# A change to a kernel

A Trainium2 kernel in raw Bass. Each change is traced through the code before it is run; then its result is given, and at the end why.

## The inputs

From the reference program:

~~~python
kernel_name = 'mk_gnn_preln_d4_gnn_r32_9aa2c1'
~~~

The reference program's inputs, by name, type and shape:

~~~text
x: float32 [3125, 256]
src: int32 [50000]
dst: int32 [50000]
edge_attr_5: float32 [50000, 5]
edge_weight: float32 [50000]
L0_gnn_edge_rep: float32 [6250, 256]
L0_gnn_W1: float32 [512, 256]
L0_gnn_g1: float32 [256]
L0_gnn_b1: float32 [256]
L0_gnn_W2a: float32 [256, 512]
L0_gnn_g2a: float32 [512]
L0_gnn_b2a: float32 [512]
L0_gnn_W2b: float32 [512, 256]
L0_gnn_g2b: float32 [256]
L0_gnn_b2b: float32 [256]
L0_gnn_epsilon: float32 []
L1_gnn_lin0_w: float32 [256, 256]
L1_gnn_lin0_b: float32 [256]
L1_gnn_conv_w: float32 [3, 256, 256]
L2_gnn_weight: float32 [256, 256]
L2_gnn_attn_l: float32 [4, 64]
L2_gnn_attn_r: float32 [4, 64]
L3_gnn_W1: float32 [256, 256]
L3_gnn_b1: float32 [256]
L3_gnn_W2: float32 [256, 256]
L3_gnn_b2: float32 [256]
L3_gnn_wa1: float32 [256]
L3_gnn_ba1: float32 [1]
L3_gnn_wa2: float32 [256]
L3_gnn_ba2: float32 [1]
~~~

## The kernel

This version passes the check below. Parts that the changes do not touch are left out, as marked.

~~~python
from contextlib import ExitStack
import concourse.bass as bass
from concourse import mybir
ALU = mybir.AluOpType
ACT = mybir.ActivationFunctionType
F32 = mybir.dt.float32
F32R = mybir.dt.float32r
BF16 = mybir.dt.bfloat16
F16 = mybir.dt.float16
U8 = mybir.dt.uint8
I32 = mybir.dt.int32
AX_X = mybir.AxisListType.X
P = 128
N = 3125
E = 50000
H = 256
NT = -(-N // P)
NP = NT * P
LAST = N - (NT - 1) * P
BLK = 448
NB = -(-N // BLK)
LD = NB * BLK
JH = H // P
NG = 7
NCH = 392
GRP = NCH // NG
NE = -(-E // P)
ROWS_E = E // P
LAST_E = E - ROWS_E * P
NBAT = NCH // 8
KS = 416
NPASS = KS // 8
KQ = KS // 2
PAT = 17152
assert GRP * NG == NCH and NBAT * 8 == NCH and NPASS * 8 == KS and (NCH * P + NT * (P - 1)) // P <= KS
BN_EPS = 1e-5
SPARE = NP * LD
TINY = 1e-20
HEADS = 4
OC = H // HEADS
XW = H + 2 * HEADS
XE = H + HEADS
GROUPS = ((0, 4), (4, 3))
GROUPS_0 = ((0, 3), (3, 3), (6, 1))
UW = 2 * BLK
RING = 6
ROWS = 4
ALPHA = 0.9
VECS = (("g2a", 4), ("b2a", 4), ("g2b", 2), ("b2b", 2), ("lin0_b", 2), ("ab1", 2), ("wa1", 2))
V0 = {name: sum(n for _, n in VECS[:k]) for k, (name, _) in enumerate(VECS)}
LOADS = 6 + len(VECS) + 2
NPAIR = -(-NT // 2)
OUTT = 8
assert (NT - 1) % OUTT == 0
LG = 5
AHEAD = 1
DRAIN_AT = 3
NSPLIT = NT // LG
EARLY = 4
FRONT = ("ix", "base", "erT", "Q", "hT", "P", "mean")
FRONT_BANKS = (0, 4, 5, 6, 7)
SORT_G = EARLY + -(-NBAT // 3)
LEFT = (GRP - SORT_G) * NG
TESTS = [range(q * LEFT // KQ, (q + 1) * LEFT // KQ) for q in range(KQ)]
TESTED = {q: SORT_G + n // NG for q in range(KQ) for n in TESTS[q] if n % NG == NG - 1}
assert len(TESTED) == GRP - SORT_G
# ... lines 67 to 73 stand in the diff
class Signal:
    def __init__(self, sem):
        self.sem, self.n, self.extra = sem, 0, 0
    def on(self, ins, by=1):
        ins.then_inc(self.sem, by)
        self.n += by
        return self.n + self.extra
def wait(eng, sem, value):
    if isinstance(value, int) and value <= 0:
        return
    eng.wait_ge(sem, value)
PASSES = ("agg0", "agg10", "agg11", "agg12", "agg3")
def groups_of(pi):
    return GROUPS_0 if pi == 0 else GROUPS
def units_of(pi):
    out = []
    for gi, (b0, nb) in enumerate(groups_of(pi)):
        if pi == 0:
            out += [(gi, t, (b,)) for t0 in range(0, NT, 2) for b in range(b0, b0 + nb) for t in range(t0, min(NT, t0 + 2))]
        else:
            out += [(gi, t, tuple(range(c, min(b0 + nb, c + 2)))) for t in range(NT) for c in range(b0, b0 + nb, 2)]
    return out
UNITS = [(pi, *u) for pi in range(5) for u in units_of(pi)]
FIRST = [min(q for q, u in enumerate(UNITS) if u[0] == pi) for pi in range(5)] + [len(UNITS)]
def unit_keys(q):
    pi, gi, _, blocks = UNITS[q]
    return [(groups_of(pi)[gi][0], j, b) for j in range(JH) for b in blocks]
def group_keys(pi, gi):
    return [k for q in range(FIRST[pi], FIRST[pi + 1]) if UNITS[q][1] == gi and UNITS[q][2] == NT - 1 for k in unit_keys(q)]
def group_start(pi, gi):
    return min(q for q in range(FIRST[pi], FIRST[pi + 1]) if UNITS[q][1] == gi)
def psum_plan():
    tg = [(j, g) for g in range(-(-NT // 4)) for j in range(JH)]
    pairs = [(g,) for g in range(-(-NT // 2))]
    dense = [[key for gi in range(len(groups_of(pi))) for key in group_keys(pi, gi)] for pi in range(5)]
    plan = []
    def add(stage, keys, who):
        plan.extend((stage, k, who) for k in keys)
    add("ix", [(0,), (1,), (2,)], "V")
    add("base", [(0,)], "V")
    add("erT", tg, "A")
    add("Q", pairs, "A")
    add("hT", tg, "A")
    add("P", pairs, "A")
    add("mean", [(0,), (1,)], "V")
    add("turn", [(0,)], "A")
    for q in range(FIRST[1]):
        if q + 1 < FIRST[1]:
            add("turn", [(q + 1,)], "A")
        if UNITS[q][2] == NT - 1:
            add("agg0", unit_keys(q), "V")
    add("h2", [(j, b) for j in range(2 * JH) for b in range(NB)], "A")
    add("h3", [(j, b) for j in range(JH) for b in range(NB)], "A")
    add("back0", pairs, "V")
    add("gT1", tg, "A")
    add("x0", [(j, b) for j in range(JH) for b in range(NB)], "A")
    add("x0n", pairs, "V")
    add("dinv", [(g,) for g in range(-(-NT // 4))], "V")
    for li in range(3):
        add(f"agg1{li}", dense[1 + li], "V")
        add(f"cv{li}", pairs, "V")
    for g in range(-(-NT // 4)):
# ... lines 136 to 146 left out
def gnn_kernel(nc, x, src, dst, edge_weight, edge_rep, W1, g1, b1, W2a, g2a, b2a, W2b, g2b, b2b,
               epsilon, lin0_w, lin0_b, conv_w, gat_w, attn_l, attn_r, aW1, ab1, aW2, ab2,
               wa1, ba1, wa2, ba2, out):
    plan = psum_plan()
    number = {(s, k): g for g, (s, k, _) in enumerate(plan)}
    nth, seen = [], {"A": 0, "V": 0}
    for _, _, who in plan:
        seen[who] += 1
        nth.append(seen[who])
    bank_of, prev_of, held = [], [], {}
    for g, (s, key, _) in enumerate(plan):
        if s in FRONT:
            k = FRONT_BANKS[g % len(FRONT_BANKS)]
        elif s == "turn":
# ... lines 161 to 168 left out
    with ExitStack() as ctx:
# ... lines 170 to 175 left out
        weights_rows = nc.dram_tensor("weights", (NP, LD), F32).ap()
# ... lines 177 to 182 left out
        pairs_rows = pairs[0:SPARE].rearrange("(r c) o -> r (c o)", c=LD)
# ... lines 184 to 200 left out
        RA, RB, RC, RD, RE, RF = (k * W_ for k in range(6))
# ... lines 202 to 205 left out
        ring_t = sb("ring", [P, RING * UW])
        ring_r = nc.alloc_sbuf_tensor_at("ring_r", [P, RING * UW], F32R, offset=ring_at)
        ring = [ring_t[:, k * UW:(k + 1) * UW] for k in range(RING)]
        zeros = ring_t[:, 0:BLK]
        R_AT = BLK
# ... lines 211 to 213 left out
        assert PAY2 + 16 * NT <= RING * UW and NCH <= 16 * NT <= BLK
# ... lines 215 to 234 left out
        hot_s = [typed(f"hot_s{k}", reg_at + 4 * at + 2 * k * BLK, KS, BF16) for k in range(8)]; at += 4 * BLK
# ... lines 236 to 262 left out
        DR = (NB - 1) * BLK
        rows_at = (tuple(RF + DR + k * UW for k in range(ROWS)),) * 4 + (
            (RF + LD, RF + LD + UW, RD + ROWS * UW, RD + (ROWS + 1) * UW),)
        assert DR + ROWS * UW <= W_ and LD + 2 * UW <= W_ and (ROWS + 2) * UW <= W_
# ... lines 267 to 270 left out
        xiT, xj_nat, a1row = view(RD, JH, NP), view(RE, NT, H), view(RF, LD)
# ... lines 272 to 275 left out
        w1 = sb("w1", [P, 2 * JH, H])
# ... lines 277 to 287 left out
        CONV = 14 * H + 2 * XW
        conv = weight(CONV, 3 * JH, H)
        w2a_flat = wts[:, 0:4 * H]
        dinv_end = w2a_flat[:, 0:BLK]
        out_pair = [w2a_flat[:, BLK:BLK + 2 * H].rearrange("p (t c) -> p t c", c=H), w2b[:, 2:4, :]]
        attn = w1[:, 0:2, :]
# ... lines 294 to 301 left out
        turned = [view(RF, 4, 2 * P), view(RF + 8 * P, 4, 2 * P), weight(CONV, 4, 2 * P),
                  w1_flat.rearrange("p (a b) -> p a b", a=4)]
        assert len(turned) == TURN
# ... lines 305 to 311 left out
        prior = sb("prior", [P, P])
# ... lines 313 to 348 left out
        filled, drained_v, drained_a = names("filled", "drained_v", "drained_a")
        drained = {"V": drained_v, "A": drained_a}
# ... lines 351 to 358 left out
        turn_stored = [sem(f"turn_stored{k}") for k in range(TURN)]
        pair_full = [sem(f"pair_full{k}") for k in range(RING // 2)]
# ... lines 361 to 373 left out
        ring_full = [sem(f"ring_full{k}") for k in range(RING)]
# ... lines 375 to 379 left out
        gat_w_ready, xt_stored, gi_ready, gat_loaded, l_stored, x_plus = names(
            "gat_w_ready", "xt_stored", "gi_ready", "gat_loaded", "l_stored", "x_plus")
# ... lines 382 to 395 left out
        def bcast(v, n):
            return v.unsqueeze(2).to_broadcast([v.shape[0], v.shape[1], n])
        def empty_bank(eng, g, also=()):
            eng.wait_ge(filled, g + 1)
# ... lines 400 to 403 left out
        for u in UNITS:
            used_by.append(used_by[-1] + (u[2] < NT - 1))
        def unit_width(q):
            return len(UNITS[q][3]) * BLK
        def wait_unit_used(eng, q):
            pi, _, t, _ = UNITS[q]
            if t == NT - 1:
                eng.wait_ge(filled, number[PASSES[pi], unit_keys(q)[-1]] + 1)
            else:
                eng.wait_ge(ring_used, used_by[q + 1])
        def ring_slot(q):
            if UNITS[q][0] == 4:
                k = (q - FIRST[4]) % (RING // 2)
                return ring_t[:, 2 * k * UW:(2 * k + 2) * UW], pair_full[k], 16 * ((q - FIRST[4]) // (RING // 2) + 1)
            return ring[q % RING], ring_full[q % RING], 16 * (q // RING + 1)
# ... lines 419 to 421 left out
        for _, _, t, _ in UNITS[:FIRST[1]]:
            pair_no.append(n_pairs)
            n_pairs += t % 2 == 1 or t == NT - 1
        def turn_slot(q):
            return pair_no[q] % TURN
        def wait_turned(eng):
            for k in range(TURN):
                eng.wait_ge(turn_stored[k], 32 * len(range(k, n_pairs, TURN)))
# ... lines 430 to 435 left out
        def low_part(q):
            if UNITS[q][0] == 0:
                return rows_split(0, q)[:, BLK:UW]
            if UNITS[q][0] == 4:
                return att_low[(q - FIRST[4]) % ROWS][:, :]
            return ring_r[:, q % RING * UW:(q % RING + 1) * UW]
        def lhs_step(pi, s):
            return {0: 0, 2: NSPLIT, 3: NSPLIT + NPAIR, 4: NSPLIT + 2 * NPAIR}[pi] + s + 1
        def high_rows(q):
            pi, _, t, _ = UNITS[q]
            w = unit_width(q)
            slot, full, n = ring_slot(q)
            if pi == 4:
                nc.scalar.wait_ge(att_mul, q - FIRST[4] + 1)
# ... lines 450 to 456 left out
            elif pi == 4:
                nc.scalar.activation(high, att[(q - FIRST[4]) % ROWS][:, 0:w], ACT.Copy).then_inc(rows_high, 1)
# ... lines 459 to 461 left out
        def low_rows(q):
            pi, _, t, _ = UNITS[q]
# ... lines 464 to 468 left out
            elif pi == 4:
                nc.vector.tensor_tensor(low, att[(q - FIRST[4]) % ROWS][:, 0:w], high, ALU.subtract).then_inc(rows_low, 1)
# ... lines 471 to 473 left out
        def low_pass(pi, skip, drain, beside=lambda u: None):
            groups = range(1, len(groups_of(pi)))
            drains = {group_start(pi, gi) + DRAIN_AT: gi - 1 for gi in groups}
            for q in range(FIRST[pi] + skip, FIRST[pi + 1]):
# ... lines 478 to 480 left out
                beside(q - FIRST[pi])
# ... lines 482 to 484 left out
        def _(sp):
            sp.wait_ge(memset_done, 1)
            full = 3 * P * P
            for raw, dram in ((raw_dst, dst), (raw_src, src), (raw_w, edge_weight)):
                sp.dma_start(raw[:, 0:3, :], dram[0:full].rearrange("(b p e) -> p b e", p=P, e=P)).then_inc(raw_ready, 16)
                sp.dma_start(raw[0:ROWS_E - 3 * P, 3, :], dram[full:ROWS_E * P].rearrange("(p e) -> p e", e=P)).then_inc(raw_ready, 16)
                sp.dma_start(raw[ROWS_E - 3 * P:ROWS_E - 3 * P + 1, 3, 0:LAST_E],
                             dram[ROWS_E * P:E].unsqueeze(0)).then_inc(raw_ready, 16)
            sp.dma_start(absg[:, :], g1.unsqueeze(0).to_broadcast([P, H])).then_inc(g_loaded, 16)
            sp.dma_start(nb_row[:, :], b1.unsqueeze(0).to_broadcast([P, H])).then_inc(g_loaded, 16)
            sp.dma_start(epsc[:, 0:1], epsilon.unsqueeze(0).to_broadcast([P, 1])).then_inc(g_loaded, 16)
            sp.dma_start(w1[:, :, :], W1.rearrange("(j p) n -> p j n", p=P)).then_inc(w1_loaded, 16)
            sp.wait_ge(memset_done, 2)
            sp.dma_start(tab_p[N:NP], zeros[0:NP - N, 0:H]).then_inc(tables_stored, 16)
            wide = zeros.unsqueeze(1).to_broadcast([P, 2 * NB, BLK])
            for t in range(NT):
                sp.dma_start(pairs_rows[t * P:(t + 1) * P].rearrange("r (a b) -> r a b", a=2 * NB), wide).then_inc(zeroed, 16)
            sp.dma_start(pairs[SPARE:SPARE + NG * P].rearrange("(p a) o -> p (a o)", p=P), zeros[:, 0:2 * NG]).then_inc(zeroed, 16)
            sp.dma_start(weights_rows[LD:NP].rearrange("r (a b) -> r a b", a=NB), wide[0:NP - LD, 0:NB, :]).then_inc(zeroed, 16)
            sp.wait_ge(low_copied, 1)
            sp.dma_start(low_rows_d[0:3 * P].rearrange("(b p) e -> p b e", p=P),
                         low_sb[:, 0:3 * P].rearrange("p (b e) -> p b e", e=P)).then_inc(low_stored, 16)
            sp.dma_start(low_rows_d[3 * P:KS], low_sb[4 * P - KS:P, 3 * P:4 * P]).then_inc(low_stored, 16)
            sp.wait_ge(low_stored, 32)
            def load_cells(g):
                sp.wait_ge(same_ready, cells_free(g))
                k, _ = cells_slot(g)
                sp.dma_start(cells_b[k], cells[g * NG:(g + 1) * NG].rearrange("a e -> (a e)").unsqueeze(0).to_broadcast([P, NG * P])).then_inc(r_loaded[k], 16)
            def load_low(i):
                if i >= 2:
                    sp.wait_ge(oT_ready, i - 1)
                sp.dma_start(dr[i % 2][:, :], low_rows_d[8 * i:8 * i + 8].rearrange("a e -> (a e)").unsqueeze(0).to_broadcast([P, 8 * P])).then_inc(dr_loaded[i % 2], 16)
            def store_z(s):
                sp.wait_ge(z_ready, 2 * s + 2)
                for q in (2 * s, 2 * s + 1):
                    sp.dma_start(zbuf[:, 2 * q:2 * q + 2, :],
                                 zz[q % ZS].rearrange("p (a c) -> p a c", c=H)).then_inc(z_stored[s % (ZS // 2)], 16)
            load_low(0)
            load_low(1)
            for i in range(NPASS):
                if i + 2 < NPASS:
                    load_low(i + 2)
                store_z(2 * i)
                store_z(2 * i + 1)
                for q in range(4 * i, 4 * i + 4):
                    if TESTED.get(q, GRP) + 2 < GRP:
                        load_cells(TESTED[q] + 2)
            for s in range(ZS // 2):
                sp.wait_ge(z_stored[s], 32 * len(range(s, KQ // 2, ZS // 2)))
            sp.wait_ge(z_acc, KQ)
            for i in range(NPASS):
                if i == 2:
                    sp.wait_ge(stat_done, 1)
                if i >= 3:
                    sp.wait_ge(m_sum, 4 * (i - 2))
                sp.dma_start(zin[i % 3], zbuf[:, 8 * i:8 * i + 8, :]).then_inc(z_loaded[i % 3], 16)
            def load_unit(q):
                pi, _, t, blocks = UNITS[q]
                slot, full, _ = ring_slot(q)
                n, c0 = unit_width(q), blocks[0] * BLK
                if pi == 4:
                    if q < FIRST[4] + RING // 2:
                        wait_unit_used(sp, FIRST[4] - 1)
                    else:
                        sp.wait_ge(att_mul, q - FIRST[4] - RING // 2 + 1)
                elif q >= RING:
                    wait_unit_used(sp, q - RING)
                if pi in (0, 4):
# ... lines 553 to 580 stand in the diff
            sp.wait_ge(cell_added, 16 * NE)
            for q in range(RING):
                load_unit(q)
            sp.dma_start(w2a, W2a.rearrange("(j p) n -> p j n", p=P)).then_inc(w_loaded, 16)
            sp.dma_start(w2b, W2b.rearrange("(j p) n -> p j n", p=P)).then_inc(w_loaded, 16)
            sp.dma_start(lin0, lin0_w.rearrange("(j p) n -> p j n", p=P)).then_inc(w_loaded, 16)
            sp.dma_start(gatw[:, :, 0:H], gat_w.rearrange("(j p) n -> p j n", p=P)).then_inc(w_loaded, 16)
            sp.dma_start(w31, aW1.rearrange("(j p) n -> p j n", p=P)).then_inc(w_loaded, 16)
            sp.dma_start(w32, aW2.rearrange("(j p) n -> p j n", p=P)).then_inc(w_loaded, 16)
            for (name, n), v in zip(VECS, (g2a, b2a, g2b, b2b, lin0_b, ab1, wa1)):
                o = V0[name]
                sp.dma_start(vec[:, o:o + n], v.rearrange("(j p) -> p j", p=P)).then_inc(w_loaded, 16)
            sp.dma_start(epsc[:, 1:2], ba1.unsqueeze(0).to_broadcast([P, 1])).then_inc(w_loaded, 16)
            sp.dma_start(epsc[:, 2:3], ba2.unsqueeze(0).to_broadcast([P, 1])).then_inc(w_loaded, 16)
            for pi in range(4):
                stream(pi)
                if pi == 0:
                    sp.wait_ge(filled, number["Q", (12,)] + 1)
                    sp.dma_start(attn[:, 0, :], attn_l.rearrange("h d -> (h d)").unsqueeze(0).to_broadcast([P, H])).then_inc(gat_loaded, 16)
                    sp.dma_start(attn[:, 1, :], attn_r.rearrange("h d -> (h d)").unsqueeze(0).to_broadcast([P, H])).then_inc(gat_loaded, 16)
            for s in range(NSPLIT):
                sp.wait_ge(drained_a, nth[number["xt", ((s + 1) * LG - 1,)]])
                if s == NSPLIT - 1:
                    sp.dma_start(tab_l.rearrange("(t p) c -> p t c", p=P), xt_nat[:, :, XE:XW]).then_inc(l_stored, 16)
                sp.dma_start(tab_x[s * LG * P:(s + 1) * LG * P].rearrange("(t p) c -> p t c", p=P),
                             xt_nat[:, s * LG:(s + 1) * LG, 0:XE]).then_inc(xt_stored, 16)
            sp.wait_ge(filled, number["h3", (JH - 1, NB - 1)] + 1)
            sp.dma_start(ab2row, ab2.unsqueeze(0).to_broadcast([P, H])).then_inc(gat_loaded, 16)
            sp.dma_start(wa2row, wa2.unsqueeze(0).to_broadcast([P, H])).then_inc(gat_loaded, 16)
            stream(4)
            for k, t0 in enumerate(range(0, NT - 1, OUTT)):
                sp.wait_ge(drained_v, nth[number["back3", ((t0 + OUTT - 1) // 2,)]])
                sp.dma_start(out[t0 * P:(t0 + OUTT) * P].rearrange("(t p) c -> p t c", p=P),
                             x_nat[:, t0:t0 + OUTT, :]).then_inc(stored, 16)
            sp.wait_ge(drained_v, nth[number["back3", (NPAIR - 1,)]])
            sp.dma_start(out[(NT - 1) * P:(NT - 1) * P + 48], x_nat[0:48, NT - 1, :]).then_inc(stored, 16)
            sp.dma_start(out[(NT - 1) * P + 48:N], x_nat[48:LAST, NT - 1, :]).then_inc(stored, 16)
            sp.wait_ge(stored, 16 * ((NT - 1) // OUTT + 2))
        @block.gpsimd
        def _(pool):
            pool.memset(ident[:, :], 0.0).then_inc(consts_ready, 1)
            pool.memset(ones[:, :], 1.0).then_inc(consts_ready, 1)
            pool.wait_ge(consts_ready, 2)
            pool.affine_select(out=ident[:, :], in_=ident[:, :], compare_op=ALU.not_equal, fill=1.0,
                               base=0, pattern=[[-1, P]], channel_multiplier=1).then_inc(consts_ready, 1)
            pool.iota(cols[:, :], [[1, P]], base=0, channel_multiplier=0, allow_small_or_imprecise_dtypes=True).then_inc(consts_ready, 1)
            pool.affine_select(out=prior[:, :], in_=ones[:, :], compare_op=ALU.is_gt, fill=0.0,
                               base=0, pattern=[[-1, P]], channel_multiplier=1).then_inc(consts_ready, 1)
            pool.affine_select(out=after_p[:, :], in_=ones[:, :], compare_op=ALU.is_gt, fill=0.0,
                               base=0, pattern=[[1, P]], channel_multiplier=-1).then_inc(consts_ready, 1)
            pool.iota(steps[:, :], [[1, KS]], base=0, channel_multiplier=0, allow_small_or_imprecise_dtypes=True).then_inc(consts_ready, 1)
            pool.iota(my_row, [[0, 1]], base=0, channel_multiplier=1, allow_small_or_imprecise_dtypes=True).then_inc(consts_ready, 1)
            pool.iota(spare, [[P, NG]], base=SPARE, channel_multiplier=1, allow_small_or_imprecise_dtypes=True).then_inc(consts_ready, 1)
            pool.iota(k_col, [[P, 4]], base=0, channel_multiplier=1, allow_small_or_imprecise_dtypes=True).then_inc(consts_ready, 1)
            def add_cell(k):
                if k % NG == 0:
                    pool.wait_ge(cells_ready, k // NG + 1)
                    wait(pool, cell_added, 16 * k)
                    pool.sem_inc(pool_go, 1)
                pool.indirect_dma_start(pairs, bass.IndirectOffsetOnAxis(ap=ix_c[:, k:k + 1], axis=0),
                                        vals[:, k, :], None, compute_op=ALU.add).then_inc(cell_added, 16)
            def gather(k):
                if k >= 8 and k % 2 == 0:
                    pool.wait_ge(z_ready, (k - 8) // 2 + 1)
                    pool.sem_inc(pool_go, 1)
                pool.indirect_dma_start(gp[:, k % 8, :], None, tab_p,
                                        bass.IndirectOffsetOnAxis(ap=s_ix[:, k:k + 1], axis=0)).then_inc(gathered[k % 8], 16)
            pool.wait_ge(zeroed, 16 * (NT + 2))
            for k in range(C_FIRST):
                add_cell(k)
            pool.wait_ge(s_ix_ready, 1)
            pool.wait_ge(tables_stored, 16 * 4)
            pool.sem_inc(pool_go, 1)
            done = C_FIRST
            for k in range(KS):
                gather(k)
                if k % C_EVERY == C_EVERY - 1:
                    add_cell(done)
                    done += 1
            for k in range(done, NE):
                add_cell(k)
            pool.memset(i_src[:, :], N).then_inc(gi_cleared, 1)
            pool.memset(i_dst[:, :], N).then_inc(gi_cleared, 1)
            pool.wait_ge(gi_cleared, 2)
            full = (NT - 1) * P
            for ix, dram in ((i_src, src), (i_dst, dst)):
                pool.dma_start(ix[:, 0:NT - 1], dram[0:full].rearrange("(t p) -> p t", p=P)).then_inc(gi_ready, 16)
                pool.dma_start(ix[0:LAST, NT - 1:NT], dram[full:N].unsqueeze(1)).then_inc(gi_ready, 16)
# ... lines 669 to 682 left out
        def _(act):
            act_step = Signal(ctx.enter_context(nc.semaphore("act_step")))
            def emptied(ins):
                ins.then_inc(drained_a, 1)
# ... lines 687 to 738 left out
            def load_cells(g):
                wait(act, same_ready, cells_free(g))
                k, _ = cells_slot(g)
                act.dma_start(cells_b[k], cells[g * NG:(g + 1) * NG].rearrange("a e -> (a e)").unsqueeze(0).to_broadcast([P, NG * P])).then_inc(r_loaded[k], 16)
            load_rows(er_nat, edge_rep[0:N], er_loaded)
            act.wait_ge(cells_stored, 32)
            load_cells(0)
            for g in range(-(-NT // 4)):
                ts = tiles_of((g,), 4)
                for j in range(JH):
                    bank = empty_bank(act, number["erT", (j, g)])
                    emptied(act.activation(erT[:, j, ts[0] * P:(ts[-1] + 1) * P], bank[:, 0:len(ts) * P], ACT.Copy))
            load_cells(1)
            copy_pairs("Q", q_nat)
            layernorm(0, stage="hT", dest=gT)
            load_cells(2)
            copy_pairs("P", g_nat)
            load_cells(3)
            load_cells(5)
            act.wait_ge(centred, 1)
            act.dma_start(nat(tab_p), g_nat[:, 0:NT - 1, :]).then_inc(tables_stored, 16)
            act.dma_start(tab_p[(NT - 1) * P:(NT - 1) * P + 48], g_nat[0:48, NT - 1, :]).then_inc(tables_stored, 16)
            act.dma_start(tab_p[(NT - 1) * P + 48:N], g_nat[48:LAST, NT - 1, :]).then_inc(tables_stored, 16)
            load_cells(4)
            for i in range(NBAT):
                act.wait_ge(unit_ready, i + 1)
                for c in range(8 * i, 8 * i + 8):
                    wait(act, sorted_n, c - 7)
                    h, u = hot_l[c % 8], unit_hot[i % 2][:, c % 8 * P:(c % 8 + 1) * P]
                    act.activation(h[:, 0:P], u, ACT.Copy, scale=pay1[:, c:c + 1])
                    act.activation(h[:, P:2 * P], u, ACT.Copy, scale=pay2[:, c:c + 1]).then_inc(lanes_ready, 1)
                if i % 3 == 0:
                    load_cells(EARLY + i // 3 + 2)
                if i == 30:
                    act.wait_ge(centred, 2)
                    act.wait_ge(tables_stored, 16 * 4)
                    act.activation(lhs_r[RB][:, :], q_nat, ACT.Copy).then_inc(q_high_ready, 1)
            for i in range(NPASS):
                for q in range(4 * i, 4 * i + 4):
                    act.wait_ge(z_ready, q + 1)
                    act.activation(zsq[q % SQ], zz[q % ZS], ACT.Square).then_inc(sq_ready, 1)
                    for c in (2 * q, 2 * q + 1) if i < NBAT else ():
                        act.activation(dist[c % 2], cols[:, :], ACT.Abs, bias=t_nlo[:, c:c + 1]).then_inc(dist_ready, 1)
                        act.wait_ge(dist_ready, c + 1)
                        wait(act, deg_done, c - 3)
                        act.activation(low[c % 4], dist[c % 2], ACT.Relu, bias=1.0, scale=-1.0).then_inc(low_ready, 1)
            act.wait_ge(g_loaded, 48)
            act.wait_ge(bn_var, 1)
            act.activation(var_t, var_t, ACT.Sqrt).then_inc(bn_std, 1)
            act.wait_ge(deg_var, 1)
            act.activation(sc[:, 1, :], sc[:, 0, :], ACT.Sqrt).then_inc(deg_std, 1)
            act.activation(gT[:, :, :], gT[:, :, :], ACT.Identity, scale=epsc[:, 3:4]).then_inc(gT_scaled, 1)
            def high_lhs(pi, s, dest, got):
                act.wait_ge(lhs_in, lhs_step(pi, s))
                act.activation(dest, got, ACT.Copy).then_inc(lhs_high, 1)
            def high_step(pi, s):
                ts = slice(s * LG, (s + 1) * LG)
                got = en if pi == 0 else view(lhs_at[pi][1], NT, H)
                high_lhs(pi, s, lhs_split(pi, 0)[:, ts, :], got[:, ts, :])
            def high_pass(pi, skip):
                for q in range(FIRST[pi] + skip, FIRST[pi + 1]):
                    high_rows(q)
            def turn_out(q):
                t, k = UNITS[q][2], turn_slot(q)
                if t % 2 == 0:
                    wait(act, turn_stored[k], 32 * (pair_no[q] // TURN))
                bank = empty_bank(act, number["turn", (q,)])
# ... lines 806 to 819 stand in the diff
                for j in range(nj):
                    for b in range(NB):
                        bank = empty_bank(act, number[stage, (j, b)])
                        emptied(act.activation(dest[:, j, b * BLK:(b + 1) * BLK], bank[:, 0:BLK], ACT.Copy))
                    r = j if stage == "h2" else 2 * JH + j
                    act.wait_ge(bnn_var, r + 1)
                    act.activation(sc[:, 1, j:j + 1], sc[:, 0, j:j + 1], ACT.Sqrt).then_inc(bnn_std, 1)
                    act.wait_ge(bnn_scale, r + 1)
                    for b in range(NB):
                        act.activation(dest[:, j, b * BLK:(b + 1) * BLK], dest[:, j, b * BLK:(b + 1) * BLK], ACT.Relu,
                                       bias=sc[:, 3, j:j + 1], scale=sc[:, 2, j:j + 1]).then_inc(bnn_relu, 1)
            layernorm(1, stage="gT1", dest=gT)
            act.wait_ge(w_loaded, 16 * LOADS)
            act.wait_ge(bnn_relu, 3 * JH * NB)
            act.wait_ge(filled, number["h3", (JH - 1, NB - 1)] + 1)
            for j in range(JH):
                for b in range(NB):
                    bank = empty_bank(act, number["x0", (j, b)])
                    emptied(act.activation(x0T[:, j, b * BLK:(b + 1) * BLK], bank[:, 0:BLK], ACT.Relu,
                                           bias=vec[:, V0["lin0_b"] + j:V0["lin0_b"] + j + 1]))
            for q in range(FIRST[1], FIRST[1] + ROWS):
                high_rows(q)
            for li in range(3):
                for gi in range(NPAIR) if li else ():
                    ts = slice(2 * gi, min(NT, 2 * gi + 2))
                    high_lhs(1 + li, gi, lhs_split(1, 0)[:, ts, :], out_pair[gi % 2][:, 0:ts.stop - ts.start, :])
                high_pass(1 + li, ROWS)
                if li < 2:
                    for q in range(FIRST[2 + li], FIRST[2 + li] + ROWS):
                        high_rows(q)
            layernorm(2, stage="gT2", dest=gT2)
            def exponentials(q):
                act.wait_ge(exp_in, q + 1)
                ts = slice(q * LG, (q + 1) * LG)
                act.activation(al[:, ts, :], al[:, ts, :], ACT.Exp).then_inc(exp_out, 1)
            layernorm(3, exponentials, "gT3", gT)
            act.wait_ge(x_plus, 1)
            for s in range(NSPLIT):
                high_step(4, s)
            for j in range(JH):
                for b in range(NB):
                    bank = empty_bank(act, number["xi", (j, b)])
                    emptied(act.activation(xiT[:, j, b * BLK:(b + 1) * BLK], bank[:, 0:BLK], ACT.Identity,
                                           bias=vec[:, V0["ab1"] + j:V0["ab1"] + j + 1]))
            for b in range(NB):
                bank = empty_bank(act, number["a1", (b,)])
                emptied(act.activation(a1row[:, b * BLK:(b + 1) * BLK], bank[:, 0:BLK], ACT.Identity,
                                       bias=epsc[:, 1:2]))
            act.wait_ge(drained_a, nth[number["a1", (NB - 1,)]])
            def sigmoid(u):
                _, gi, t, blocks = UNITS[FIRST[4] + u]
                if u >= ROWS:
                    wait_unit_used(act, FIRST[4] + u - ROWS)
                if gi == 0 and blocks[0] == 0 and t % LG == 0:
                    act.wait_ge(xj_ready, t // LG + 1)
                c0, w = blocks[0] * BLK, unit_width(FIRST[4] + u)
                act.activation(att[u % ROWS][:, 0:w], a1row[:, c0:c0 + w], ACT.Sigmoid,
                               bias=a2[:, t:t + 1]).then_inc(att_sig, 1)
            for u in range(AHEAD):
                sigmoid(u)
            for q in range(FIRST[4], FIRST[5]):
                if q + AHEAD < FIRST[5]:
                    sigmoid(q + AHEAD - FIRST[4])
                high_rows(q)
        @block.tensor
        def _(pe):
            def open_bank(g):
                if prev_of[g] is not None:
                    pe.wait_ge(drained[plan[prev_of[g]][2]], nth[prev_of[g]])
                return ps[bank_of[g]]
            def to_T(stage, src_nat, done, base, behind=None):
                for gi in range(-(-NT // 4)):
                    for j in range(JH):
# ... lines 893 to 899 left out
                        m.then_inc(filled, 1)
# ... lines 901 to 904 left out
            def node_rows(stage, lhs, rhs, width=H, per=2, nk=JH, base=0, block_ready=None):
                for gi in range(-(-NT // per)):
                    bank = open_bank(number[stage, (gi,)])
                    ts = tiles_of((gi,), per)
                    if block_ready:
                        wait_block(block_ready, min(NB - 1, ((ts[-1] + 1) * P - 1) // BLK))
# ... lines 911 to 915 left out
                    m.then_inc(filled, 1)
            def wait_block(name, b):
                for b0, nb in groups_of(PASSES.index(name)):
                    if b0 <= b < b0 + nb:
                        pe.wait_ge(drained_v, nth[number[name, (b0, JH - 1, b)]])
            def node_cols(stage, w, rhs, nj, nk, relu_ready=None, block_ready=None):
                for j in range(nj):
                    for b in range(NB):
# ... lines 924 to 928 left out
                        for k in range(nk):
                            m = pe.matmul(bank[:, 0:BLK], w[:, k, j * P:(j + 1) * P], rhs[:, k, b * BLK:(b + 1) * BLK],
                                          start=(k == 0), stop=(k == nk - 1))
                        m.then_inc(filled, 1)
            def back(stage, src_T, block_ready=None, tail=None, relu_ready=None):
                for gi in range(-(-NT // 2)):
                    bank = open_bank(number[stage, (gi,)])
                    ts = tiles_of((gi,), 2)
                    if block_ready:
                        wait_block(block_ready, min(NB - 1, ((ts[-1] + 1) * P - 1) // BLK))
                    if relu_ready is not None:
                        pe.wait_ge(bnn_relu, relu_ready + min(NB, -(-(ts[-1] + 1) * P // BLK)))
# ... lines 941 to 946 left out
                    m.then_inc(filled, 1)
            def turn(q):
                _, full, n = ring_slot(q)
                pe.wait_ge(full, n)
                bank = open_bank(number["turn", (q,)])
                for i, (o, w) in enumerate(W3):
                    m = pe.transpose(bank[0:w, i * P:(i + 1) * P], counted(q)[:, o:o + w, 1], ident[:, :])
                m.then_inc(filled, 1)
            def dense(pi):
                name = PASSES[pi]
                if pi == 0:
                    turn(0)
                for q in range(FIRST[pi], FIRST[pi + 1]):
                    if q + 1 < FIRST[1]:
                        turn(q + 1)
                    _, gi, t, blocks = UNITS[q]
                    if gi == 0 and blocks[0] == 0:
                        if pi == 1:
                            pe.wait_ge(drained_v, nth[number["x0n", (t // 2,)]])
# ... lines 966 to 969 left out
                    for j in range(JH):
                        lhs = [lhs_split(pi, part)[:, t, j * P:(j + 1) * P] for part in range(2)]
                        for part, rows in ((0, high), (0, low), (1, high)):
                            for b in blocks:
# ... lines 974 to 977 left out
                                c = (b - blocks[0]) * BLK
                                m = pe.matmul(bank[:, 0:BLK], lhs[part], rows[:, c:c + BLK], start=first, stop=last)
                                if last:
                                    m.then_inc(filled, 1)
# ... lines 982 to 994 left out
            for f, (flat, ready) in enumerate(((f_dst, (raw_cvt, 1)), (f_src, (raw_cvt, 2)), (raw_w, (raw_ready, 16 * 9)))):
# ... lines 996 to 999 left out
                m.then_inc(filled, 1)
# ... lines 1001 to 1003 left out
            pe.matmul(bank[:, 32:32 + NT], ones[:, :], tot[:, :], start=True, stop=True).then_inc(filled, 1)
# ... lines 1005 to 1008 left out
            pe.wait_ge(drained_a, nth[number["erT", (JH - 1, 6)]])
            node_rows("Q", erT, w1, base=JH)
            to_T("hT", g_nat, ln_out, 0)
            pe.wait_ge(drained_a, nth[number["hT", (JH - 1, 6)]])
            node_rows("P", gT, w1)
            group_totals(1)
            for k, nat_t in enumerate((g_nat, q_nat)):
                bank = open_bank(number["mean", (k,)])
                pe.wait_ge(drained_a, nth[number["P" if k == 0 else "Q", (NPAIR - 1,)]])
                for t in range(NT):
                    m = pe.matmul(bank[:, 0:H], ones[:, :], nat_t[:, t, :], start=(t == 0), stop=(t == NT - 1))
                m.then_inc(filled, 1)
            group_totals(2)
            pe.wait_ge(drained_v, nth[number["mean", (1,)]])
            group_totals(3)
            for i in range(NBAT):
# ... lines 1025 to 1031 left out
                if i == 0:
                    pe.wait_ge(tile_col, 1)
                    for b in range(4):
                        m = pe.matmul(ps[7][:, b * P:(b + 1) * P], t_col[:, b:b + 1].to_broadcast([P, P]), ident[:, :],
# ... lines 1036 to 1108 left out
            pe.wait_ge(drained_a, nth[number["gT1", (JH - 1, 6)]])
            node_cols("x0", lin0, gT, JH, JH)
            pe.wait_ge(drained_a, nth[number["x0", (JH - 1, NB - 1)]])
            pe.wait_ge(sup_tail, 1)
            back("x0n", x0T)
            for gi in range(-(-NT // 4)):
                bank = open_bank(number["dinv", (gi,)])
                ts = tiles_of((gi,), 4)
                for t in ts:
                    m = pe.matmul(bank[:, (t - ts[0]) * P:(t - ts[0] + 1) * P],
                                  dinv[:, t:t + 1].to_broadcast([P, P]), ident[:, :], start=True, stop=True)
                m.then_inc(filled, 1)
# ... lines 1121 to 1126 left out
            def row_group(g):
                pe.wait_ge(drained_a, nth[number["gT2", (JH - 1, g)]])
                for t in tiles_of((g,), 4):
# ... lines 1130 to 1133 left out
                    m.then_inc(filled, 1)
            to_T("gT2", g_nat, ln_out, 2 * NT, behind=row_group)
            to_T("gT3", g_nat, ln_out, 3 * NT)
            pe.wait_ge(drained_a, nth[number["gT3", (JH - 1, 6)]])
            node_rows("xj", gT, w32)
            node_cols("xi", w31, gT, JH, JH)
            for b in range(NB):
                bank = open_bank(number["a1", (b,)])
                for k in range(JH):
                    pe.wait_ge(xi_ready, k * NB + b + 1)
                    m = pe.matmul(bank[:, 0:BLK], vec[:, V0["wa1"] + k:V0["wa1"] + k + 1].to_broadcast([P, P]),
                                  xiT[:, k, b * BLK:(b + 1) * BLK], start=(k == 0), stop=(k == JH - 1))
                m.then_inc(filled, 1)
# ... lines 1147 to 1149 left out
        def _(v):
# ... lines 1151 to 1156 left out
            def after(g):
                v.wait_ge(drained_v, nth[g])
# ... lines 1159 to 1200 left out
            v.scalar_tensor_tensor(cell_cp, f_dst, float(LD), f_src, ALU.mult, ALU.add).then_inc(cells_ready_cp, 1)
# ... lines 1202 to 1212 left out
            do(v.scalar_tensor_tensor(t_cell, t_dst, float(LD), s_bank[:, 0:NCH], ALU.mult, ALU.add))
# ... lines 1214 to 1219 left out
            spare_n = spare.unsqueeze(1).to_broadcast([P, GRP, NG])
# ... lines 1221 to 1266 left out
            v.tensor_tensor(w1[:, :, :], w1[:, :, :], sign.unsqueeze(1).to_broadcast([P, 2 * JH, H]), ALU.mult).then_inc(w1_signed, 1)
# ... lines 1268 to 1280 left out
            do(v.tensor_tensor(begun, k_col.unsqueeze(2).to_broadcast([P, 4, NT]),
                               first.unsqueeze(1).to_broadcast([P, 4, NT]), ALU.is_ge))
# ... lines 1283 to 1285 left out
            one_n = ones[:, 0:1].to_broadcast([P, NCH])
# ... lines 1287 to 1298 left out
            v.wait_ge(filled, number["erT", (JH - 1, 6)] + 1)
# ... lines 1300 to 1304 left out
            def centre(k, nat_t):
# ... lines 1306 to 1308 left out
                v.tensor_tensor(nat_t, nat_t, mean_row.unsqueeze(1).to_broadcast([P, NT, H]), ALU.subtract).then_inc(centred, 1)
                v.wait_ge(centred, k + 1)
            def one_hots(i):
                wait(v, lanes_ready, 8 * (i - 1))
                v.tensor_tensor(unit_hot[i % 2][:, :].rearrange("p (k e) -> p k e", k=8), cols_ps.unsqueeze(1).to_broadcast([P, 8, P]),
# ... lines 1314 to 1321 left out
            def degree_rows(i):
                wait(v, deg_done, 8 * (i - 1))
                cs, h = slice(8 * i, 8 * i + 8), hw[i % 2]
                do(v.tensor_tensor(h[:, :, NT:2 * NT], cols_ps[:, 0:NT].unsqueeze(1).to_broadcast([P, 8, NT]), bcast(t_hi[:, cs], NT),
# ... lines 1326 to 1421 left out
            def destinations(i):
                wait(v, m_sum, 4 * (i - 1))
                v.tensor_tensor(hot_d[i % 2], cols_ps.unsqueeze(1).to_broadcast([P, 8, P]), bcast(s_low[:, 8 * i:8 * i + 8], P),
                                ALU.is_equal).then_inc(hotd_ready, 1)
            def messages(i):
                v.wait_ge(z_loaded[i % 3], 16 * (i // 3 + 1))
                v.tensor_tensor(zin[i % 3], zin[i % 3], nb_ps.unsqueeze(1).to_broadcast([P, 8, H]),
# ... lines 1429 to 1431 left out
            for i in range(NPASS):
# ... lines 1433 to 1439 left out
                for k in range(8 * i, 8 * i + 8):
# ... lines 1441 to 1444 left out
                    v.tensor_tensor(at_t, at_t, ps[4 + q % 4][:, k % 2 * H:(k % 2 + 1) * H].unsqueeze(1), ALU.add).then_inc(en_added, 1)
# ... lines 1446 to 1461 left out
            def drain_agg0(gi):
                for key in group_keys(0, gi):
                    bank = empty_bank(v, number["agg0", key])
                    _, j, b = key
                    bs = slice(b * BLK, (b + 1) * BLK)
                    emptied(v.scalar_tensor_tensor(uT[:, j, bs], bank[:, 0:BLK], neg_a[:, j:j + 1], gT[:, j, bs],
# ... lines 1468 to 1476 left out
            v.wait_ge(gat_loaded, 32)
            for k, (side, j) in enumerate((side, j) for side in range(2) for j in range(JH)):
                do(v.tensor_tensor(attn_tmp[:, 0, :], gatw[:, j, 0:H], attn[:, side, :], ALU.mult))
# ... lines 1480 to 1482 left out
            for r, (stage, src_T, nj, gam, bet) in enumerate((("h2", h2T, 2 * JH, "g2a", "b2a"), ("h3", h3T, JH, "g2b", "b2b"))):
                for j in range(nj):
                    for b in range(NB):
                        v.wait_ge(drained_a, nth[number[stage, (j, b)]])
                        last = v.bn_stats(stats[:, j * NB + b, :], src_T[:, j, b * BLK:min(N, (b + 1) * BLK)])
# ... lines 1488 to 1495 left out
            v.memset(h3T[:, :, LD:NP], 0.0).then_inc(tail0, 1)
            layernorm(1, lambda q: add_pairs("back0", step_pairs(q)))
            v.wait_ge(filled, number["h3", (JH - 1, NB - 1)] + 1)
            v.memset(x0T[:, :, LD:NP], 0.0)
            v.memset(supT[:, :, LD:NP], 0.0).then_inc(sup_tail, 1)
            v.wait_ge(filled, number["x0", (JH - 1, NB - 1)] + 1)
# ... lines 1502 to 1507 left out
            for gi in range(-(-NT // 4)):
                bank = empty_bank(v, number["dinv", (gi,)])
                o = gi * 4 * P
                end = min(o + 4 * P, LD)
                pieces = [(row, lo, max(o, lo), min(end, hi)) for row, lo, hi in ((dinv_row, 0, DR), (dinv_end, DR, LD))
# ... lines 1513 to 1519 left out
            def drain_agg1(li, gi):
                for key in group_keys(1 + li, gi):
                    bank = empty_bank(v, number[f"agg1{li}", key])
                    _, j, b = key
                    bs = slice(b * BLK, (b + 1) * BLK)
                    scale_row = dinv_row[:, bs] if b < NB - 1 else dinv_end
                    do(v.tensor_tensor(supT[:, j, bs], bank[:, 0:BLK], scale_row, ALU.mult))
# ... lines 1527 to 1534 left out
            for q in range(FIRST[1], FIRST[1] + ROWS):
                low_rows(q)
            for li in range(3):
                low_pass(1 + li, ROWS, lambda gi: drain_agg1(li, gi), add_layers if li == 2 else lambda u: None)
                if li < 2:
                    for q in range(FIRST[2 + li], FIRST[2 + li] + ROWS):
# ... lines 1541 to 1567 left out
            def mix_heads(q):
# ... lines 1569 to 1574 left out
                for hd in range(HEADS):
                    last = v.tensor_tensor(mix[:, ts, hd * OC:(hd + 1) * OC], xt_edge[:, ts, hd * OC:(hd + 1) * OC],
                                           al[:, ts, hd:hd + 1].to_broadcast([P, LG, OC]), ALU.mult)
# ... lines 1578 to 1586 left out
            v.wait_ge(gat_loaded, 64)
            products = [w2a_flat[:, k * H:(k + 1) * H] for k in range(4)] + [w2b[:, 2, :]]
            for s in range(NSPLIT):
                ts = slice(s * LG, (s + 1) * LG)
                for gi in step_pairs(s):
                    pair, got = pair_bank("xj", gi)
                    n = pair.stop - pair.start
                    emptied(v.tensor_tensor(xj_nat[:, pair, :], got, ab2row.unsqueeze(1).to_broadcast([P, n, H]), ALU.add))
# ... lines 1595 to 1606 left out
            for j in range(JH):
                for b in range(NB):
                    v.wait_ge(drained_a, nth[number["xi", (j, b)]])
                    bs = slice(b * BLK, (b + 1) * BLK)
                    v.scalar_tensor_tensor(xiT[:, j, bs], xiT[:, j, bs], 0.2, xiT[:, j, bs], ALU.mult,
                                           ALU.max).then_inc(xi_ready, 1)
            def drain_out(gi):
                for key in group_keys(4, gi):
                    bank = empty_bank(v, number["agg3", key])
                    _, j, b = key
                    emptied(v.tensor_copy(outT[:, j, b * BLK:(b + 1) * BLK], bank[:, 0:BLK]))
            def count_att(u):
                q = FIRST[4] + u
                w = unit_width(q)
                _, full, n = ring_slot(q)
# ... lines 1622 to 1626 left out
            for q in range(FIRST[4], FIRST[5]):
                if q == group_start(4, 1) + DRAIN_AT:
                    drain_out(0)
                if q + AHEAD < FIRST[5]:
                    count_att(q + AHEAD - FIRST[4])
                low_rows(q)
            drain_out(1)
            v.memset(outT[:, :, LD:NP], 0.0).then_inc(out_t, 1)
# ... lines 1635 to 1657 left out
~~~

## The check

Each version is built for the chip and then run in the instruction-level simulator with its race detector on. The run must end, and the outputs must be finite and agree with the reference within bounds. A version can fail by a data race, a semaphore race, a deadlock, NaN or inf, wrong values, a read of memory that it has not written, or a refusal by the build. The simulator fills memory that was never written with NaN and refuses most reads of bytes that still belong to an earlier tile. The race detector takes semaphore waits and drains, with what follows from them, as order. Queue order serves between TensorE's matmuls and transposes, except in the row-tile case below; on another engine it does not order a compute instruction's write after an earlier compute instruction's read, whatever the distance. It also counts as data races, when nothing orders them, two engines on one PSUM bank and 32-partition quadrant, reads included; two matmuls from different row tiles of one tiling mode into one bank and quadrant; and two Pool instructions in which different Q7 cores both read or both write the same 16 partitions, the cores being counted from each operand's start partition. A wait on an engine's compute instruction covers its earlier compute instructions. Most reads of SBUF or PSUM bytes last written under another tensor's name are refused, padding included.

## Change 1, to the kernel above

~~~diff
--- before.py
+++ after.py
@@ -67,7 +67,6 @@
 ZS, SQ = 8, 4
 C_FIRST = 19 * NG
 C_EVERY = 4
-TURN_LAG = 1
 TURN_LEAD = 2
 TURN = 4
 W3 = ((0, P), (P, P), (2 * P, P), (3 * P, BLK - 3 * P))
@@ -553,28 +552,12 @@
                     sp.dma_start(slot[:, 0:2 * n], pairs_rows[t * P:(t + 1) * P, 2 * c0:2 * (c0 + n)]).then_inc(full, 16)
                 else:
                     sp.dma_start(slot[:, 0:n], weights_rows[t * P:(t + 1) * P, c0:c0 + n]).then_inc(full, 16)
-            def store_turned(q):
-                _, _, t, (b,) = UNITS[q]
-                if t % 2 == 0 and t < NT - 1:
-                    return
-                k, c0 = turn_slot(q), t // 2 * 2 * P
-                n = min(2 * P, LD - c0)
-                sp.wait_ge(drained_a, nth[number["turn", (q,)]])
-                sp.dma_start(weights_rows[b * BLK:b * BLK + 3 * P, c0:c0 + n].rearrange("(i p) c -> p i c", p=P),
-                             turned[k][:, 0:3, 0:n]).then_inc(turn_stored[k], 16)
-                sp.dma_start(weights_rows[b * BLK + 3 * P:(b + 1) * BLK, c0:c0 + n],
-                             turned[k][0:BLK - 3 * P, 3, 0:n]).then_inc(turn_stored[k], 16)
             def stream(pi):
                 if pi == 1:
                     wait_turned(sp)
                     sp.dma_start(conv[:, :, :], conv_w.rearrange("l (j p) n -> p (l j) n", p=P)).then_inc(conv_loaded, 16)
                 for q in range(FIRST[pi] + (RING if pi == 0 else 0), FIRST[pi + 1]):
                     load_unit(q)
-                    if pi == 0 and q >= RING + TURN_LAG:
-                        store_turned(q - RING - TURN_LAG)
-                if pi == 0:
-                    for q in range(FIRST[1] - RING - TURN_LAG, FIRST[1]):
-                        store_turned(q)
             sp.wait_ge(en_added, KS)
             sp.wait_ge(cells_ready, GRP)
             sp.wait_ge(zeroed, 16 * (NT + 2))
@@ -806,14 +789,29 @@
                 n = min(P, LD - t * P)
                 emptied(act.activation(turned[k][:, :, t % 2 * P:t % 2 * P + n],
                                        bank.rearrange("p (i c) -> p i c", i=4)[:, :, 0:n], ACT.Copy))
+            def store_turned(q):
+                _, _, t, (b,) = UNITS[q]
+                if t % 2 == 0 and t < NT - 1:
+                    return
+                k, c0 = turn_slot(q), t // 2 * 2 * P
+                n = min(2 * P, LD - c0)
+                act.wait_ge(drained_a, nth[number["turn", (q,)]])
+                act.dma_start(weights_rows[b * BLK:b * BLK + 3 * P, c0:c0 + n].rearrange("(i p) c -> p i c", p=P),
+                             turned[k][:, 0:3, 0:n]).then_inc(turn_stored[k], 16)
+                act.dma_start(weights_rows[b * BLK + 3 * P:(b + 1) * BLK, c0:c0 + n],
+                             turned[k][0:BLK - 3 * P, 3, 0:n]).then_inc(turn_stored[k], 16)
             for q in range(FIRST[1]):
                 if q % ROWS == 0 and q // ROWS < NSPLIT:
                     high_step(0, q // ROWS)
                 high_rows(q)
+                if q > TURN_LEAD:
+                    store_turned(q - TURN_LEAD - 1)
                 if q >= TURN_LEAD:
                     turn_out(q - TURN_LEAD)
             for q in range(FIRST[1] - TURN_LEAD, FIRST[1]):
+                store_turned(q - 1)
                 turn_out(q)
+            store_turned(FIRST[1] - 1)
             for stage, dest, nj in (("h2", h2T, 2 * JH), ("h3", h3T, JH)):
                 if stage == "h3":
                     act.wait_ge(filled, number["h2", (2 * JH - 1, NB - 1)] + 1)
~~~

### Trace

1. Hunks in order.
 - Constants: `TURN_LAG` is removed; `TURN_LEAD = 2` and `TURN = 4` stay.
 - SP block: `store_turned` is removed, with its `sp.wait_ge(drained_a, ...)`, its two DMAs from `turned[k]` to `weights_rows` (semaphores `turn_stored[k]`), and its calls inside and after `stream(0)`.
 - ACT block: the same function is added on `act`, called before each `turn_out`, with a last call after the loop.

2. Removed name. The printed uses of `TURN_LAG` were in `stream`, and all of them go. The sections left out may hold others, but nothing printed needs it. `turn_slot`, `pair_no`, `turned` and `W3` are unchanged.

3. Units and pairs. Pass 0 has 7 blocks of 25 tiles, so `FIRST[1]` = 175. Each block has 13 pairs (t = 0/1, ..., 22/23, 24 alone), so `n_pairs` = 91, numbered 0 to 90. Slot 3 holds pairs 3, 7, ..., 87. The last group `(6, 1)` covers q = 150..174 with t = q - 150, and pair 87 is t = 18, 19, that is q = 168, 169.

4. Is every store issued once, and after its data?
 - At q = 3, ACT calls `store_turned(0)` (t even, returns) and then `turn_out(1)`. At q = 4 it calls `store_turned(1)`, after `turn_out(1)` was issued.
 - Middle, q = 102: `store_turned(99)`, then `turn_out(100)`.
 - The loop ends at q = 174 with `store_turned(171)` and `turn_out(172)`. The tail gives `store_turned(172)`, `turn_out(173)`, `store_turned(173)`, `turn_out(174)`, then `store_turned(174)`.
 - All of 0..174 are visited once. The wait `act.wait_ge(drained_a, nth[number["turn", (q,)]])` is met by ACT's own earlier copy, so it does not wait on a later ACT instruction.

5. Can the slot wait hang, or be met by the wrong increment? `turn_out` at even t waits `turn_stored[k]` at `32 * (pair_no[q] // TURN)`. For pair 4 in slot 0 that is 32, from pair 0's two DMAs of 16 each. Pair 0 (q = 0, 1) was stored at ACT iteration 4, and pair 4 begins at q = 8, at iteration 10. The next store into that slot follows this wait, so one pair's increments at a time are in flight on each semaphore. The count is a full one, as the Trainium skill's DMA page requires. No cycle and no semaphore race appears here.

6. Are the DMAs legal on ACT? They are plain copies from SBUF to DRAM; the skill's DMA page names ACT as an HWDGE issuer. The shapes are those removed from SP. For t = 24, `c0` = 3072 and `n = min(256, 64)` = 64. The destination rows stay below 3136, while the zero fill covers `weights_rows[LD:NP]`, which is 3136..3199, so the two do not overlap.

7. Readers of `weights_rows`. `stream(1)` begins with `wait_turned(sp)`, which requires the full count on all four semaphores. Slot 3 has 22 pairs, so 704. The later loads and the `conv` load, which shares its space with `turned[2]`, follow that wait. This closes for `weights_rows` and `conv`.

8. What else did the removed SP code order? The removed calls put `sp.wait_ge(drained_a, ...)` for every odd unit, and for q = 174, before the end of `stream(0)`. The next SP lines in program order are:
 `sp.wait_ge(filled, number["Q", (12,)] + 1)`
 `sp.dma_start(attn[:, 0, :], attn_l...)` and `attn[:, 1, :]`.
 With `attn = w1[:, 0:2, :]`, these write `w1`. The fourth staging slot is `w1_flat.rearrange("p (a b) -> p a b", a=4)`. The line that defines `w1_flat` is left out; by name and size it is `w1` flattened: 4 x 256 = 1024 elements, exactly `[P, 4, 2 * P]`. Rows 0 and 1 of `turned[3]` are then the bytes of `attn`.

9. Do the remaining SP waits still place the `attn` loads after the ACT writes to `turned[3]`?
 - The `Q` wait belongs to the front stage, long before the turns.
 - The last load is q = 174, with q >= RING = 6, so `wait_unit_used(sp, 168)`. Unit 168 has t = 18 < 24, so this is a wait on `ring_used`, for the use of unit 168.
 - On TensorE the order in `dense` is `turn(169)` and then the products of unit 168. The use of unit 168 therefore implies that the transposes up to 169 were issued, and that `high_rows(168)` was done.
 - ACT copies bank 169 out in `turn_out(169)`, which comes at iteration q = 171, after `high_rows(171)`. Unit 168's products need nothing from that iteration. `turn_out(168)` likewise sits at iteration 170.
 - `open_bank` for turn 169 waits only for an earlier holder's drain; it cannot cover the copy of turn 169 itself.
 So SP can issue the `attn` DMAs while ACT still has to write `turned[3]` for pair 87.

10. Does another printed wait close that gap? `stream(0)` now contains only `load_unit`, and the first `wait_turned(sp)` stands in `stream(1)`, after the `attn` loads. The DMA of pair 87 that reads `turned[3]` is issued from ACT still later, at iteration 172, and its completion count is not awaited before `attn` either. The skill's DMA page says that the completion semaphore is the ordering an author has, and that different DMAs are otherwise not ordered. The earlier SP waits at least ordered the ACT writes ahead of the `attn` DMAs, and both the store and the load were then issued from SP in sequence. Now the ACT activation write, the ACT-issued store read and the SP-issued load write of the same `w1` bytes have no semaphore path between them.

11. Would values also suffer? If `attn` lands first, ACT's copy overwrites the attention vectors; if it lands between copy and store, wrong weights reach DRAM. Both are finite errors that follow from the same missing order. The race detector reports the pair of accesses itself.

12. Remaining place: `turned[0]` and `turned[1]` in `RF`. Nothing nearer than `w1` is met on SP.

13. Weighing. The store schedule, counts and DRAM order close in steps 4 to 7. The fault is the `attn` load into `w1` against `turned[3]` of pair 87, which lost the `drained_a` waits that left with the SP block. The one unseen piece is the `w1_flat` line, whose size agrees with `w1`. The forecast is a data race in SBUF, with wrong values only as its consequence.

Verdict before the run: it fails with a data race (chance of passing: 7 in 100).

### Result

The version failed with a data race.

~~~text
RaceCondition: Single-core race (core 0)
WRITE(w1) without proper synchronization with prior op READ(w1) that updates turn_stored3 to 656, but this WRITE only waited on turn_stored3 >= 640. Both are SDMA packets (numbered per (queue, engine) ring, over the whole run, in the order their producers registered them): prior is packets on HWDGE queue of Activation (qActDynamicHW) engines 0,1,2,3,4,5,6,7,8,9,10,11,12,13,14,15 (#200 on engine 0); current is packets on HWDGE queue of SP (qSPDynamicHW) engines 0,1,2,3,4,5,6,7,8,9,10,11,12,13,14,15 (#578 on engine 0): different DMA queues, and nothing but a waited semaphore orders packets acros [cut]
Prior Instruction I-9673 : ACT DMACopy wait:S[drained_a]>=216 out=[dt.float32@weights_set+8430848:[[3136, 128], [401408, 3], [1, 256]]] in=[dt.float32@w1_set:[[1024, 128], [256, 3], [1, 256]]] queue=qActDynamicHW mode=Copy oob_is_err=True cce_op=AluOpType.bypass single_packet=False ant_dge_precooked=True  update:S[turn_stored3]+=16
Current Instruction I-1094 :  SP DMACopy wait:S[filled]>=31 out=[dt.float32@w1_set:[[1024, 128], [1, 256]]] in=[dt.float32@in_L2_gnn_attn_l_dram_set:[[0, 128], [1, 256]]] queue=qSPDynamicHW mode=Copy oob_is_err=True cce_op=AluOpType.bypass single_packet=False ant_dge_precooked=True  update:S[gat_loaded]+=16
  F
~~~

## Why change 1 failed

Another version passed the same check. Against the failing version:

~~~diff
--- before.py
+++ after.py
@@ -555,6 +555,8 @@
             def stream(pi):
                 if pi == 1:
                     wait_turned(sp)
+                    sp.dma_start(attn[:, 0, :], attn_l.rearrange("h d -> (h d)").unsqueeze(0).to_broadcast([P, H])).then_inc(gat_loaded, 16)
+                    sp.dma_start(attn[:, 1, :], attn_r.rearrange("h d -> (h d)").unsqueeze(0).to_broadcast([P, H])).then_inc(gat_loaded, 16)
                     sp.dma_start(conv[:, :, :], conv_w.rearrange("l (j p) n -> p (l j) n", p=P)).then_inc(conv_loaded, 16)
                 for q in range(FIRST[pi] + (RING if pi == 0 else 0), FIRST[pi + 1]):
                     load_unit(q)
@@ -577,10 +579,6 @@
             sp.dma_start(epsc[:, 2:3], ba2.unsqueeze(0).to_broadcast([P, 1])).then_inc(w_loaded, 16)
             for pi in range(4):
                 stream(pi)
-                if pi == 0:
-                    sp.wait_ge(filled, number["Q", (12,)] + 1)
-                    sp.dma_start(attn[:, 0, :], attn_l.rearrange("h d -> (h d)").unsqueeze(0).to_broadcast([P, H])).then_inc(gat_loaded, 16)
-                    sp.dma_start(attn[:, 1, :], attn_r.rearrange("h d -> (h d)").unsqueeze(0).to_broadcast([P, H])).then_inc(gat_loaded, 16)
             for s in range(NSPLIT):
                 sp.wait_ge(drained_a, nth[number["xt", ((s + 1) * LG - 1,)]])
                 if s == NSPLIT - 1:
~~~

After holding `W1`, `w1` is reused, among other views, by `attn = w1[:, 0:2, :]` and the fourth staging slot, `w1_flat.rearrange(...)`; the message shows both as `w1_set`.

Prior I-9673 is the ACT store. Its offset 8430848 is 2688·3136 + 1280, so `b` = 6 and `c0` = 1280: t = 11, q = 161, pair 83. Pair 83 is the 21st in slot 3, so its first DMA takes `turn_stored3` from 640 to 656. The 640 reaches SP likely through ACT's wait in `turn_out(160)`, `32 * (83 // 4)`, followed by `ring_used`. I-1094 waits only on `filled` from stage `Q`, so nothing shows that read complete before `attn_l` is written.

Before the change both DMAs were on SP's queue. The message objects to different queues; the DMA page says that within one queue of one engine a completed later descriptor means earlier ones finished reading.

In the repair, the `attn` loads follow `wait_turned(sp)`, which needs 32·22 = 704 on that semaphore, and the old loads are deleted. This cures the order, since each store also waits for its copy.

The deciding rule, in the message and the DMA page, is that only a waited completion semaphore orders different queues. A chip can give wrong values: `attn` may overwrite staged data, or a later copy may overwrite `attn`. Not run.

The trace in hindsight. The forecast was right. Steps 8 to 10 decided it: shared `w1` bytes, a stale `Q` wait, and the store moved to another queue.

Step 13 says "`turned[3]` of pair 87, which lost the `drained_a` waits"; the reported pair is 83, and with those waits SP queue order went too. Pair 83's copy, `turn_out(161)`, is at iteration 163, before `high_rows(168)`. Pair 87 is also unordered by the printed lines, but unnamed.

Step 8 says "every odd unit, and for q = 174"; the waits came at odd t and every t = 24, so also q = 72, 73, 74, 147, 148, 149.

Step 8's guess about the left-out `w1_flat` line is settled by `w1_set`. Step 9's `open_bank` remark rests on left-out bank lines. The activation write of steps 9 and 10 is not named by the message.

Step 10 says "no semaphore path between them"; the ACT store does wait on `drained_a` for its copy, and what is missing is a path from either of them to the `attn` load.

Step 1 says "called before each `turn_out`" and "inside and after `stream(0)`"; `turn_out(0)` at q = 2 has no such call before it, and the removed calls were all inside `stream(0)`, the last ones after its loop.

To carry over. When a DMA that reads a staging buffer moves to another issuing engine, look for later writes to the same bytes that relied on the old queue's order, aliases included. Require a waited semaphore that shows the read complete before each that is on another queue than the read.
